# A change to a kernel

A Trainium2 kernel in raw Bass. Each change is traced through the code before it is run; then its result is given, and at the end why.

## The inputs

The reference program's inputs, by name, type and shape:

~~~text
L0_attn_a_X_embed: float32 [8, 512, 256]
L0_attn_a_Wq: float32 [256, 256]
L0_attn_a_bq: float32 [256]
L0_attn_a_Wk: float32 [256, 256]
L0_attn_a_bk: float32 [256]
L0_attn_a_Wv: float32 [256, 256]
L0_attn_a_bv: float32 [256]
L0_attn_a_Wo: float32 [256, 256]
L0_attn_a_bo: float32 [256]
L0_attn_b_W_qkv: float32 [256, 768]
L0_attn_b_b_qkv: float32 [768]
L0_attn_b_W_out: float32 [256, 256]
L0_attn_b_b_out: float32 [256]
L0_attn_b_rel_bias: float32 [513, 16]
L0_ffn_Wg: float32 [256, 8]
L0_ffn_Ws1: float32 [256, 512]
L0_ffn_Ws3: float32 [256, 512]
L0_ffn_Ws2: float32 [512, 256]
L0_ffn_We1: float32 [8, 256, 512]
L0_ffn_We3: float32 [8, 256, 512]
L0_ffn_We2: float32 [8, 512, 256]
~~~

## The kernel

This version passes the check below. Parts that the changes do not touch are left out, as marked.

~~~python
import concourse.bass as bass
from concourse import mybir
from contextlib import ExitStack
F32 = mybir.dt.float32
F32R = mybir.dt.float32r
ALU = mybir.AluOpType
ACT = mybir.ActivationFunctionType
AX = mybir.AxisListType
P = 128
D = 256
KD = D // P
HEADS = 16
DH = D // HEADS
T = 4096
TILES = T // P
EPS = 1e-5
def wait(eng, sem, value):
    if not isinstance(value, int) or value > 0:
        eng.wait_ge(sem, value)
def wait_apart(eng, sem, value):
# ... lines 21 to 28 stand in the diff
    G = 4
    EXT_COPIES = P // TILES
    SCALE = 1.0 / D
    We1, We3, We2 = experts
# ... lines 33 to 44 stand in the diff
        ident = sb("ident", [P, P])
        ident_r = sb("ident_r", [P, P], F32R)
        w_qkv = sb("w_qkv", [P, KD, 3 * D])
        w_o = sb("w_o", [P, KD, D])
# ... lines 49 to 54 stand in the diff
        rstd = sb("rstd", [P, 2])
        xn = sb("xn", [P, 2, D])
        xn_T = sb("xn_T", [P, 2, KD, P])
        qk = sb("qk", [P, 2, 2 * D])
        v_t = sb("v_t", [P, 2, D])
        parts = sb("parts", [P, 2, HEADS, 8, DH])
        qk_T = sb("qk_T", [P, 2, HT, HEADS, R], F32R)
        k_T = sb("k_T", [P, 2, HT, HEADS * R], F32R)
# ... lines 63 to 67 left out
        rs_t = sb("rs_t", [P, 2, HEADS])
# ... lines 69 to 74 left out
        S = [pb(f"s{i}") for i in range(4)]
        M = [pb(f"m{i}") for i in range(3)]
        RS = pb("rs")
# ... lines 78 to 80 left out
        w_high_ready = sem("w_high_ready")
        w_low_ready = sem("w_low_ready")
        split_stored = [sem(f"split_stored{p}") for p in range(2)]
        blank = sb("blank", [P, ROW])
# ... lines 85 to 90 stand in the diff
        ident_ready = sem("ident_ready")
        x_loaded = [sem(f"x_loaded{p}") for p in range(2)]
        stats_done = sem("stats_done")
        mv_done = sem("mv_done")
        pool_step = sem("pool_step")
        xn_ready = sem("xn_ready")
# ... lines 97 to 100 left out
        qk_ready = sem("qk_ready")
        v_ready = sem("v_ready")
        v_stored = [sem(f"v_stored{p}") for p in range(2)]
        hi_ready = sem("hi_ready")
        parts_ready = sem("parts_ready")
        t_ps = sem("t_ps")
        t_by_act = sem("t_by_act")
        t_by_dve = sem("t_by_dve")
        k_T_moved = [sem(f"k_T_moved{n}") for n in range(4)]
        s_done = sem("s_done")
        k_T_padded = sem("k_T_padded")
# ... lines 112 to 125 left out
        block = ctx.enter_context(nc.Block())
# ... lines 127 to 132 left out
        def has(i, back):
            return not isinstance(i, int) or i >= back
# ... lines 135 to 143 left out
        def _(sp):
            def load_x(j, p, h):
                tile = j % TILES if isinstance(j, int) else sp.snap(j % TILES, min_val=0, max_val=TILES - 1)
                wait(sp, xn_ready, j - 1)
                sp.dma_start(x_t[:, p, :], x_in[bass.ts(tile, P), :]).then_inc(x_loaded[p], 16)
            def store_v(j, p, h):
                wait(sp, v_ready, j + 1)
                sp.dma_start(v_d[bass.ts(j, P), :], v_t[:, p, :]).then_inc(v_stored[p], 16)
            def move_k(j, p, n):
                wait(sp, t_by_dve if n % 2 else t_by_act, 2 * j + 1 + n // 2)
                if n == 0:
                    wait(sp, s_done, 16 * (j - 1))
                sp.dma_start(k_T[0:64, p, :, n * P:(n + 1) * P].bitcast(F32),
                             qk_T[64:P, p, :, 4 * n:4 * n + 4, :].rearrange("p e c r -> p e (c r)").bitcast(F32))\
                    .then_inc(k_T_moved[n], 16)
            def post_loads(j, p, h):
# ... lines 160 to 165 left out
                sp.dma_start(v_p[:, p, :], v_d[bass.ts(j, P), :]).then_inc(post_loaded[p], 16)
                sp.dma_start(x_p[:, p, :], x_in[bass.ts(j, P), :]).then_inc(post_loaded[p], 16)
                wait(sp, rs_stored, 16 * (j + 1))
                sp.dma_start(rs_t[:, p, :], rs_d.rearrange("e (r c) -> (e r) c", c=HEADS)[bass.ts(j, P), :])\
                    .then_inc(post_loaded[p], 16)
            def store_y(j, p, h):
                wait(sp, y_ready, j + 1)
                sp.dma_start(x_out[bass.ts(j, P), :], y_t[:, p, :]).then_inc(y_stored[p], 16)
            def load_raw(j, p, h):
                fixed = isinstance(j, int)
# ... lines 176 to 180 left out
            def store_split(j, p, h):
                wait_apart(sp, w_low_ready, j + 1)
                sp.dma_start(up_d[bass.ts(h, P), :, p * WU:(p + 1) * WU], w_split[:, p, :, 0:WU].bitcast(F32))\
# ... lines 184 to 206 stand in the diff
                if has(i, 1):
                    post_loads(i - 1, 1 - p, h - 1 + p)
                if has(i, 2):
                    store_y(i - 2, p, h - 1)
                for n in range(4):
                    move_k(i + 1, 1 - p, n)
                load_raw(i + 1, 1 - p, h + p)
# ... lines 214 to 219 stand in the diff
            run(sp, step)
            post_loads(TILES - 1, 1, TILES // 2 - 1)
            store_y(TILES - 2, 0, TILES // 2 - 1)
            store_y(TILES - 1, 1, TILES // 2 - 1)
            sp.wait_ge(blanks_filled, 16 * len(token_rows))
# ... lines 225 to 227 left out
            for p in range(2):
                sp.wait_ge(split_stored[p], 2 * 16 * (TILES // 2))
                sp.wait_ge(y_stored[p], 16 * (TILES // 2))
# ... lines 231 to 252 stand in the diff
                                        ALU.subtract, ALU.mult).then_inc(xn_ready, 1)
            def split(j, p, h):
                wait(pool, qk_ready, j + 1)
                wait_apart(pool, t_ps, 4 * (j - 1))
                for m, hi, lo in ((0, slice(0, 2), slice(2, 4)), (1, slice(4, 8, 2), slice(5, 8, 2))):
                    src = qk[:, p, m * D:(m + 1) * D].rearrange("p (c x) -> p c x", x=DH).unsqueeze(1)\
                        .broadcast_to([P, 2, HEADS, DH])
                    nc.gpsimd.tensor_scalar(parts[:, p, :, hi, :].rearrange("p c a x -> p a c x").bitcast(F32R), src,
                                            1.0, None, ALU.mult)\
                        .then_inc(hi_ready, 1)
                for m, hi, lo in ((0, slice(0, 2), slice(2, 4)), (1, slice(4, 8, 2), slice(5, 8, 2))):
                    src = qk[:, p, m * D:(m + 1) * D].rearrange("p (c x) -> p c x", x=DH).unsqueeze(1)\
                        .broadcast_to([P, 2, HEADS, DH])
                    wait(pool, hi_ready, 2 * j + 1 + m)
                    nc.gpsimd.tensor_tensor(parts[:, p, :, lo, :].rearrange("p c a x -> p a c x").bitcast(F32R), src,
                                            parts[:, p, :, hi, :].rearrange("p c a x -> p a c x"), ALU.subtract).then_inc(parts_ready, 1)
            def weigh(j, p, h):
# ... lines 270 to 273 left out
                nc.gpsimd.tensor_tensor(o_t[:, p, :].rearrange("p (c x) -> p c x", x=DH),
                                        v_p[:, p, :].rearrange("p (c x) -> p c x", x=DH),
                                        rs_t[:, p, :].unsqueeze(2).broadcast_to([P, HEADS, DH]),
                                        ALU.mult).then_inc(out_ready, 1)
            def split_weights(j, p, h):
                wait(pool, raw_loaded[p], 32 * (h + 1))
                wait_apart(pool, split_stored[p], 32 * h)
                nc.gpsimd.tensor_copy(w_split[:, p, 0, :], w_raw[:, p, :]).then_inc(w_high_ready, 1)
# ... lines 282 to 293 stand in the diff
                normalise(i + 3, 1 - p, h + 1 + p)
                split(i + 2, p, h + 1)
                split_weights(i, p, h)
            run(pool, step)
# ... lines 298 to 303 stand in the diff
        def _(act):
            def copy_xn_T(j, p, h):
                wait(act, xt_ps, j + 1)
                wait(act, v_ps, j - 1)
                nc.scalar.activation(xn_T[:, p, :, :], M[XT_BANK][:, 0:D].rearrange("p (k t) -> p k t", k=KD),
                                     ACT.Copy).then_inc(xn_T_ready, 1)
            def copy_t(j, p, n):
                wait(act, t_ps, 4 * j + n + 1)
                wait(act, s_done, 16 * (j - 1))
                wait(act, k_T_moved[n], 16 * (j - 1))
                nc.scalar.activation(t_out(p, n), M[T_BANK[n]][:].rearrange("p (c e r) -> p c e r", c=4, e=HT), ACT.Copy)\
                    .then_inc(t_by_act, 1)
            def exp(i, p, g, e):
# ... lines 317 to 321 left out
                nc.scalar.activation(e_t[:, g, e, :], S[e][:], ACT.Exp, bias=shift,
                                     scale=-1.0, accum_out=den[:, g, e:e + 1]).then_inc(exp_done, 1)
            def copy_rs(j):
                wait(act, rs_done, 4 * (j + 1))
                wait(act, rs_stored, 16 * j)
                nc.scalar.activation(rs_sb[:].rearrange("p (r c) -> p r c", c=HEADS),
                                     RS[:].rearrange("p (c r) -> p r c", c=HEADS), ACT.Copy).then_inc(rs_copied, 1)
            def copy_o_T(j):
                wait(act, ot_ps, j + 1)
# ... lines 331 to 338 stand in the diff
                for s in range(16):
                    exp(i, p, s // 4, s % 4)
                    if s == ACT_OT and has(i, 2):
                        copy_o_T(i - 2)
                    if s == ACT_RS and has(i, 1):
# ... lines 344 to 346 left out
                    if s in ACT_T:
                        copy_t(i + 1, 1 - p, ACT_T[s])
# ... lines 349 to 352 left out
        @block.vector
        def _(dve):
            def statistics(j, p):
                wait(dve, x_loaded[p], 16 * (j // 2 + 1) if isinstance(j, int) else 8 * (j - p) + 16)
                wait(dve, mv_done, j)
                nc.vector.bn_stats(stats[:], x_t[:, p, :]).then_inc(stats_done, 1)
                wait(dve, stats_done, j + 1)
                wait_apart(dve, xn_ready, j - 1)
                nc.vector.bn_aggr(mean_var[:, p, :], stats[:]).then_inc(mv_done, 1)
            def add_qk(j, p):
                wait(dve, qk_ps, j + 1)
                wait(dve, parts_ready, 2 * (j - 1))
                nc.vector.tensor_tensor(qk[:, p, :], M[QK_BANK][:], b_qkv[:, 0:2 * D], ALU.add).then_inc(qk_ready, 1)
            def add_v(j, p):
                wait(dve, v_ps, j + 1)
                wait(dve, v_stored[p], 16 * (j // 2) if isinstance(j, int) else 8 * (j - p))
                nc.vector.tensor_tensor(v_t[:, p, :], M[V_BANK][:, 0:D], b_qkv[:, 2 * D:3 * D], ALU.add)\
                    .then_inc(v_ready, 1)
            def copy_t(j, p, n):
                wait(dve, t_ps, 4 * j + n + 1)
                wait(dve, s_done, 16 * (j - 1))
                wait(dve, k_T_moved[n], 16 * (j - 1))
                nc.vector.tensor_copy(t_out(p, n), M[T_BANK[n]][:].rearrange("p (c e r) -> p c e r", c=4, e=HT))\
                    .then_inc(t_by_dve, 1)
            def maximum(i, g, e):
                wait(dve, s_done, 16 * i + 4 * g + e + 1)
                nc.vector.tensor_reduce(neg_max[:, 4 * (g % 2) + e:4 * (g % 2) + e + 1], S[e][:], AX.X, ALU.min)\
                    .then_inc(max_done, 1)
            def invert(group, gp):
                wait(dve, exp_done, 4 * (group + 1))
                nc.vector.reciprocal(inv[:, gp, :], den[:, gp, :]).then_inc(inv_done, 1)
            def add_residual(j, p):
                wait(dve, wo_ps, j + 1)
# ... lines 386 to 406 stand in the diff
                    if s in DVE_INV and has(4 * i, -DVE_INV[s]):
                        invert(4 * i + DVE_INV[s], DVE_INV[s] % 4)
                    if s == DVE_Y and has(i, 2):
                        add_residual(i - 2, p)
                    if s in DVE_T:
                        copy_t(i + 1, 1 - p, DVE_T[s])
                    if s == DVE_STATS:
                        statistics(i + 3, 1 - p)
# ... lines 415 to 422 left out
        @block.tensor
        def _(pe):
            def transpose_x(j, p):
                wait(pe, xn_ready, j + 1)
                wait(pe, y_ready, j - 3)
                wait(pe, xn_T_ready, j)
                for k in range(KD):
                    last = nc.tensor.transpose(M[XT_BANK][:, k * P:(k + 1) * P], xn[:, p, k * P:(k + 1) * P], ident[:])
                last.then_inc(xt_ps, 1)
# ... lines 432 to 445 stand in the diff
                                            start=k == 0, stop=k == KD - 1)
# ... lines 447 to 457 stand in the diff
                    wait(pe, xn_T_ready, j + 2)
                for c in range(4):
                    last = nc.tensor.transpose(M[T_BANK[n]][:, c * P:(c + 1) * P].bitcast(F32R),
                                               parts[:, p, 4 * n + c, :, :].rearrange("p a x -> p (a x)")
                                               .bitcast(F32R), ident_r[:])
                last.then_inc(t_ps, 1)
# ... lines 464 to 475 stand in the diff
                last.then_inc(rs_done, 1)
            def transpose_o(j, p):
                wait(pe, out_ready, j + 1)
                if isinstance(j, int) and j >= TILES - 2:
                    wait(pe, t_by_dve, 2 * (TILES + 1))
# ... lines 481 to 484 left out
            def output(j, p):
                wait(pe, o_T_ready, j + 1)
                for k in range(KD):
# ... lines 488 to 504 stand in the diff
                        wait(pe, t_by_act, 2 * (i + 1))
                        wait(pe, t_by_dve, 2 * (i + 1))
                    if s % 4 == 0:
                        wait(pe, k_T_moved[s // 4], 16 * (i + 1))
                    scores(i, p, s // 4, s % 4)
                    if s in PE_R and has(4 * i, -PE_R[s]):
                        g = PE_R[s] % 4
                        row_sums(i, 4 * i + PE_R[s], g)
                    if s == PE_OT and has(i, 2):
                        transpose_o(i - 2, p)
                    if s == PE_WO and has(i, 2):
# ... lines 516 to 520 left out
                    if s in PE_QK:
                        project_qk(i + 2, p, PE_QK.index(s))
                    if s == PE_V:
                        project_v(i + 2, p)
# ... lines 525 to 531 left out
    nc.clear_and_free_semaphores(sems)
    nc.all_engine_barrier()
MAX_REL = 256
SEQ = 512
# ... lines 536 to 596 stand in the diff
        def sb(name, shape, dt=F32):
            return ctx.enter_context(nc.sbuf_tensor("ab_" + name, shape, dt))
        def pb(name):
            return ctx.enter_context(nc.psum_tensor("ab_" + name, [P, 512], F32))
        sems = []
        def sem(name):
            sems.append(nc.alloc_semaphore("ab_" + name))
            return sems[-1]
# ... lines 605 to 609 left out
        b_qkv = sb("b_qkv", [P, 3 * D])
        b_o = sb("b_o", [P, D])
        minus_half = sb("minus_half", [P, 1])
        toep = sb("toep", [P, HEADS, TOEP])
        x_t = sb("x_t", [P, 2, D])
        stats = sb("stats", [P, 6])
        mean_var = sb("mean_var", [P, 2, 2])
        rstd = sb("rstd", [P, 2])
        xn = sb("xn", [P, 2, D])
        xn_T = sb("xn_T", [P, 2, KD, P])
        qk = sb("qk", [P, 2 * D])
        parts = sb("parts", [P, 2, HEADS, 4, DH])
        q_T = sb("q_T", [P, HEADS // 2, SEQ], F32R)
        q_apart = sb("q_apart", [P, 2, HEADS, P], F32R)
        k_T = sb("k_T", [P, 2, HEADS // 2, SEQ], F32R)
# ... lines 625 to 634 left out
        S = [pb(f"s{i}") for i in range(3)]
# ... lines 636 to 638 left out
        w_loaded = sem("w_loaded")
        toep_loaded = [sem(f"toep_loaded{q}") for q in range(4)]
        wq_scaled = sem("wq_scaled")
        ident_zeroed = sem("ident_zeroed")
# ... lines 643 to 649 left out
        pool_step = sem("pool_step")
        xn_ready = sem("xn_ready")
# ... lines 652 to 655 left out
        qk_ready = sem("qk_ready")
        v_ready = sem("v_ready")
        hi_ready = sem("hi_ready")
        parts_ready = sem("parts_ready")
        t_ps = sem("t_ps")
        t_by_act = sem("t_by_act")
        t_by_dve = sem("t_by_dve")
# ... lines 663 to 681 left out
        block = ctx.enter_context(nc.Block())
# ... lines 683 to 690 left out
        def has(i, back):
            return not isinstance(i, int) or i >= back
# ... lines 693 to 721 left out
        def _(sp):
            def load_x(j, k):
                tile = j % N if isinstance(j, int) else sp.snap(j % N, min_val=0, max_val=N - 1)
                wait(sp, xn_ready, j - 1)
                sp.dma_start(x_t[:, k % 2, :], x_in[bass.ts(tile, P), :]).then_inc(x_loaded[k % 2], 16)
            def move_q(j, k):
                wait_apart(sp, t_by_act, 3 * j + 1)
                wait_apart(sp, t_by_dve, j + 1)
                wait_apart(sp, s_done, 16 * (j - 1))
                at = k % IB * P
                for lo in (0, 64):
                    sp.dma_start(q_apart[lo:lo + 64, k % 2, lo // 64:HEADS:2, :].bitcast(F32),
                                 q_T[lo:lo + 64, :, at:at + P].bitcast(F32)).then_inc(q_moved[k % 2], 16)
            def load_xp(i, k):
                wait(sp, y_ready, i - 1)
                sp.dma_start(x_p[:, k % 2, :], x_in[bass.ts(i, P), :]).then_inc(xp_loaded[k % 2], 16)
            def store_y(j, k):
                wait(sp, y_ready, j + 1)
                sp.dma_start(x_out[bass.ts(j, P), :], y_t[:, k % 2, :]).then_inc(y_stored[k % 2], 16)
            sp.dma_start(w_qkv[:], W_qkv.rearrange("(k p) n -> p k n", p=P)).then_inc(w_loaded, 16)
            sp.dma_start(b_qkv[:], b_qkv_d.partition_broadcast(P)).then_inc(w_loaded, 16)
            sp.dma_start(w_o[:], W_out.rearrange("(k p) n -> p k n", p=P)).then_inc(w_loaded, 16)
            sp.dma_start(b_o[:], b_out.partition_broadcast(P)).then_inc(w_loaded, 16)
# ... lines 745 to 769 left out
        def _(pool):
            unity = o_t[:, 0, 0:P]
            nc.gpsimd.memset(unity, 0.0).then_inc(ident_zeroed, 1)
            nc.gpsimd.memset(minus_half[:], -0.5).then_inc(ident_zeroed, 1)
            nc.gpsimd.memset(v_t[:], 0.0).then_inc(v_cleared, 1)
            pool.wait_ge(ident_zeroed, 2)
            nc.gpsimd.affine_select(out=unity, in_=unity, compare_op=ALU.not_equal, fill=1.0, base=0,
                                    pattern=[[-1, P]], channel_multiplier=1).then_inc(ident_ready, 1)
# ... lines 778 to 780 left out
            nc.gpsimd.memset(v_t[:].rearrange("p b i h w -> p (b i h) w")[:, :, DH:DH + 1], 1.0).then_inc(v_ones, 1)
            def normalise(j, k):
                p = k % 2
                wait_apart(pool, mv_done, j + 1)
                nc.gpsimd.tensor_scalar(rstd[:, p:p + 1], mean_var[:, p, 1:2], EPS, None, ALU.add)\
                    .then_inc(pool_step, 1)
                wait(pool, pool_step, 2 * j + 1)
                nc.gpsimd.tensor_tensor(rstd[:, p:p + 1], rstd[:, p:p + 1], minus_half[:], ALU.pow)\
                    .then_inc(pool_step, 1)
                wait(pool, pool_step, 2 * j + 2)
                wait_apart(pool, xt_ps, j - 1)
                nc.gpsimd.tensor_scalar(xn[:, p, :], x_t[:, p, :], mean_var[:, p, 0:1], rstd[:, p:p + 1],
                                        ALU.subtract, ALU.mult).then_inc(xn_ready, 1)
            def split(j):
                wait(pool, qk_ready, j + 1)
                wait_apart(pool, t_ps, 4 * (j - 1) if in_prologue(j) else 4 * j)
                for m in range(2):
                    nc.gpsimd.tensor_scalar(high_part(j, m).bitcast(F32R), unsplit(j, m), 1.0, None, ALU.mult)\
                        .then_inc(hi_ready, 1)
                if not in_prologue(j):
                    for m in range(2):
                        wait(pool, hi_ready, 2 * j + 1 + m)
                        nc.gpsimd.tensor_tensor(low_part(j, m).bitcast(F32R), unsplit(j, m), high_part(j, m),
                                                ALU.subtract).then_inc(parts_ready, 1)
# ... lines 805 to 821 left out
        def t_out(n, k):
            at, pairs = k % IB * P, slice(n % 2 * 4, n % 2 * 4 + 4)
# ... lines 824 to 838 left out
        def _(act):
# ... lines 840 to 844 left out
            def copy_t(j, k, n):
                wait(act, t_ps, 4 * j + n + 1)
                wait(act, s_done, t_out_free(j, k, n))
                nc.scalar.activation(t_out(n, k), psum_heads(M[T_BANK[n]][:]), ACT.Copy).then_inc(t_by_act, 1)
# ... lines 849 to 898 left out
        def _(dve):
            def statistics(j, k):
                wait(dve, x_loaded[k % 2], own(j, k))
                wait(dve, mv_done, j)
                nc.vector.bn_stats(stats[:], x_t[:, k % 2, :]).then_inc(stats_done, 1)
                wait(dve, stats_done, j + 1)
                wait_apart(dve, xn_ready, j - 1)
                nc.vector.bn_aggr(mean_var[:, k % 2, :], stats[:]).then_inc(mv_done, 1)
# ... lines 907 to 917 left out
            def copy_t(j, k, n):
                wait(dve, t_ps, 4 * j + n + 1)
                wait(dve, s_done, t_out_free(j, k, n))
                nc.vector.tensor_copy(t_out(n, k), psum_heads(M[T_BANK[n]][:])).then_inc(t_by_dve, 1)
            def add_bias(i, k, s):
                n = 16 * i + s
                at = SEQ - P - k % IB * P
# ... lines 925 to 1000 left out
        def _(pe):
# ... lines 1002 to 1012 left out
            def project_qk(j, k):
                wait(pe, xn_T_ready, j + 1)
                if in_prologue(j):
                    wait(pe, qk_ready, j)
                else:
                    wait(pe, t_by_act, 3 * j - 1)
                for c in range(KD):
                    last = nc.tensor.matmul(QK(j), xn_T[:, k % 2, c, :], w_qkv[:, c, 0:2 * D],
                                            start=c == 0, stop=c == KD - 1)
                last.then_inc(qk_ps, 1)
            def project_v(j, k):
                if in_prologue(j):
                    wait(pe, v_ready, j)
                else:
                    wait(pe, t_by_act, 3 * j)
                wait(pe, y_ready, j - AHEAD - 2)
                for c in range(KD):
                    last = nc.tensor.matmul(V(j), xn_T[:, k % 2, c, :], w_qkv[:, c, 2 * D:3 * D],
                                            start=c == 0, stop=c == KD - 1)
                last.then_inc(v_ps, 1)
# ... lines 1033 to 1154 left out
E = 8
TOP = 2
FF = 512
# ... lines 1158 to 1161 left out
GT = 2
PAIRS = TILES // GT
STEPS = PAIRS * KF
PAIR = GT * P
# ... lines 1166 to 1168 left out
ROW = D + TOP + 1
SLOTS = 4
SLOT_W = KD * 2 * 2 * FF + KF * 2 * D
PASSES = ((0, 0), (0, 1), (1, 0))
def up_weights(k, part, col):
    at = (k * 2 + part) * 2 * FF + col
    return slice(at, at + FF)
def up_block(k, part, col):
    at = (k * 2 + part) * 2 * FF + col
    return slice(at, at + P)
def down_weights(k, part):
    at = KD * 2 * 2 * FF + (k * 2 + part) * D
    return slice(at, at + D)
def build_ffn(nc, tag, x_in, Wg, Ws1, Ws3, Ws2, up_d, down_d, x_out, rows_d):
    with ExitStack() as ctx:
        def sb(name, shape, dt=F32):
            return ctx.enter_context(nc.sbuf_tensor(tag + name, shape, dt))
        def sem(name):
            return ctx.enter_context(nc.semaphore(tag + name))
        RX, RL = 8, 4
# ... lines 1189 to 1191 left out
        minus_half = sb("minus_half", [P, 2])
# ... lines 1193 to 1201 left out
        mean_var = sb("mean_var", [P, RX, GT, 2])
        rstd = sb("rstd", [P, RX, GT])
# ... lines 1204 to 1219 left out
        before = sb("before", [P, E, E])
# ... lines 1221 to 1252 left out
        x_t = late[:, 0:4 * ROW].rearrange("p (r n) -> p r n", r=4)
# ... lines 1254 to 1285 left out
        pool_step = sem("pool_step")
        shift_ready = sem("shift_ready")
        xn_ready = sem("xn_ready")
# ... lines 1289 to 1309 left out
        w_loaded = [sem(f"w_loaded{i}") for i in range(SLOTS)]
# ... lines 1311 to 1332 left out
        block = ctx.enter_context(nc.Block())
# ... lines 1334 to 1418 left out
        def _(pool):
# ... lines 1420 to 1423 left out
            nc.gpsimd.affine_select(out=ident[:], in_=ident[:], compare_op=ALU.not_equal, fill=1.0, base=0,
                                    pattern=[[-1, P]], channel_multiplier=1).then_inc(consts_ready, 1)
            nc.gpsimd.affine_select(out=fold[:], in_=fold[:], compare_op=ALU.not_equal, fill=1.0, base=0,
                                    pattern=[[-1, E]], channel_multiplier=1).then_inc(consts_ready, 1)
            pool.wait_ge(consts_ready, 5)
            nc.gpsimd.affine_select(out=fold[:], in_=fold[:], compare_op=ALU.not_equal, fill=1.0, base=-E,
                                    pattern=[[-1, E]], channel_multiplier=1).then_inc(consts_ready, 1)
# ... lines 1431 to 1457 left out
            def distances():
                pool.wait_ge(s_low_ready, 2 * KF)
                for h in range(2):
                    nc.gpsimd.iota(apart_i[:, h, 0:TILES * E], pattern=[[E, TILES], [1, E]], base=-P * h,
                                   channel_multiplier=-1).then_inc(earlier_step, 1)
                    nc.gpsimd.iota(apart_i[:, h, TILES * E:NW], pattern=[[1, E]], base=E * P,
                                   channel_multiplier=-1).then_inc(earlier_step, 1)
# ... lines 1465 to 1471 left out
            def triangles():
# ... lines 1473 to 1476 left out
                nc.gpsimd.affine_select(out=below[:], in_=below[:], compare_op=ALU.is_gt, fill=0.0, base=0,
                                        pattern=[[1, P]], channel_multiplier=-1).then_inc(route_consts, 1)
                nc.gpsimd.affine_select(out=before[:], in_=before[:], compare_op=ALU.is_gt, fill=0.0, base=0,
                                        pattern=[[1, E], [-1, E]], channel_multiplier=0).then_inc(route_consts, 1)
# ... lines 1481 to 1543 left out
        def _(act):
            def normalise(u):
                r = u % RX
                wait(act, shift_ready, u + 1)
                for i in range(GT):
                    last = nc.scalar.activation(xn_all[:, GT * u + i, 0:D], xn_all[:, GT * u + i, 0:D], ACT.Identity,
                                                bias=shift[:, r, i:i + 1], scale=rstd[:, r, i:i + 1])
                last.then_inc(xn_ready, 1)
# ... lines 1552 to 1626 left out
        def _(dve):
# ... lines 1628 to 1894 left out
        def _(pe):
            def transpose_tokens(u):
                wait(pe, xn_ready, u + 1)
# ... lines 1898 to 2071 left out
def build_network(nc, x, a_w, b_w, f_w, out):
    def dram(name, shape):
        return nc.dram_tensor(name, shape, F32).ap()
    x1, x2, x3 = [dram(name, (T + P, D)) for name in ("after_a", "after_f1", "after_b")]
    v_d = dram("a_values", (T + 2 * P, D))
    rs_d = dram("a_row_sums", (TILES * 4, SEQ))
    token_rows = [dram("token_rows" + n, (T + P, ROW)) for n in "12"]
    ext_d = dram("bias_rows", (HEADS, P * EXT))
    up_d = dram("experts_up", (E * D, 2, 2 * FF))
# ... lines 2081 to 2091 stand in the diff
A_NAMES = ["L0_attn_a_" + n for n in ("Wq", "bq", "Wk", "bk", "Wv", "bv", "Wo", "bo")]
B_NAMES = ["L0_attn_b_" + n for n in ("W_qkv", "b_qkv", "W_out", "b_out", "rel_bias")]
F_NAMES = ["L0_ffn_" + n for n in ("Wg", "Ws1", "Ws3", "Ws2", "We1", "We3", "We2")]
def kernel(**inputs):
# ... lines 2096 to 2103 left out
    aps = {name: nc.dram_tensor(name, a.shape, mybir.dt.from_np(a.dtype), kind="ExternalInput").ap()
# ... lines 2105 to 2110 left out
~~~

## The check

Each version is built for the chip and then run in the instruction-level simulator with its race detector on. The run must end, and the outputs must be finite and agree with the reference within bounds. A version can fail by a data race, a semaphore race, a deadlock, NaN or inf, wrong values, a read of memory that it has not written, or a refusal by the build. The simulator fills memory that was never written with NaN and refuses most reads of bytes that still belong to an earlier tile.

## Change 1, to the kernel above

~~~diff
--- before.py
+++ after.py
@@ -21,8 +21,8 @@
     wait(eng, sem, value)
     if not isinstance(value, int):
         eng.nop(nofuse=True)
-def build_attention_a(nc, x_in, Wq, bq, Wk, bk, Wv, bv, Wo, bo, x_out, v_d, rs_d, token_rows, ext_sb, ext_d,
-                      experts, up_d, down_d, sems_so_far):
+def build_attention_a(nc, x_in, Wq, bq, Wk, bk, Wv, bv, Wo, bo, x_out, v_d, rs_d, token_rows, rel_bias, ext_d,
+                      experts, up_d, down_d):
     HT = 4
     R = P // HT
     L = R * HEADS
@@ -33,12 +33,14 @@
     UP_ROWS = [w.rearrange("e d f -> (e d) f") for w in (We1, We3)]
     DOWN_ROWS = We2.rearrange("e f d -> (e f) d")
     WU, WD = FF, D
+    NR = 2 * MAX_REL + 1
+    LO = EXT // 2 - MAX_REL
     with ExitStack() as ctx:
         def sb(name, shape, dt=F32):
             return ctx.enter_context(nc.sbuf_tensor("aa_" + name, shape, dt))
         def pb(name):
             return ctx.enter_context(nc.psum_tensor("aa_" + name, [P, 512], F32))
-        sems = list(sems_so_far)
+        sems = []
         def sem(name):
             sems.append(nc.alloc_semaphore("aa_" + name))
             return sems[-1]
@@ -49,6 +51,11 @@
         b_qkv = sb("b_qkv", [P, 3 * D])
         b_o = sb("b_o", [P, D])
         minus_half = sb("minus_half", [P, 1])
+        ext_sb = sb("ext_sb", [HEADS, EXT])
+        r_t = sb("r_t", [P, NR // P, HEADS])
+        r_last = sb("r_last", [1, HEADS])
+        minus_flip = sb("minus_flip", [P, P])
+        minus_one = sb("minus_one", [1, 1])
         x_t = sb("x_t", [P, 2, D])
         stats = sb("stats", [P, 6])
         mean_var = sb("mean_var", [P, 2, 2])
@@ -85,6 +92,13 @@
         blank_ready = sem("blank_ready")
         blanks_filled = sem("blanks_filled")
         ext_stored = sem("ext_stored")
+        r_loaded = sem("r_loaded")
+        flip_zeroed = sem("flip_zeroed")
+        flip_ready = sem("flip_ready")
+        flip_ps = sem("flip_ps")
+        mid_ready = sem("mid_ready")
+        ext_ready = sem("ext_ready")
+        wqk_loaded = sem("wqk_loaded")
         w_loaded = sem("w_loaded")
         wq_scaled = sem("wq_scaled")
         ident_zeroed = sem("ident_zeroed")
@@ -184,23 +198,27 @@
                     .then_inc(split_stored[p], 16)
                 sp.dma_start(down_d[bass.ts(j, P), :, :], w_split[:, p, :, WU:WU + WD].bitcast(F32))\
                     .then_inc(split_stored[p], 16)
-            for w, part in ((Wq, 0), (Wk, 1), (Wv, 2)):
+            def load_weight(w, b, part, loaded):
                 sp.dma_start(w_qkv[:, :, part * D:(part + 1) * D], w.rearrange("(k p) n -> p k n", p=P))\
-                    .then_inc(w_loaded, 16)
-            for b, part in ((bq, 0), (bk, 1), (bv, 2)):
-                sp.dma_start(b_qkv[:, part * D:(part + 1) * D], b.partition_broadcast(P)).then_inc(w_loaded, 16)
+                    .then_inc(loaded, 16)
+                sp.dma_start(b_qkv[:, part * D:(part + 1) * D], b.partition_broadcast(P)).then_inc(loaded, 16)
+            load_x(0, 0, 0)
+            load_x(1, 1, 0)
+            load_weight(Wq, bq, 0, wqk_loaded)
+            load_weight(Wk, bk, 1, wqk_loaded)
+            load_weight(Wv, bv, 2, w_loaded)
+            load_x(2, 0, 1)
             sp.dma_start(w_o[:], Wo.rearrange("(k p) n -> p k n", p=P)).then_inc(w_loaded, 16)
             sp.dma_start(b_o[:], bo.partition_broadcast(P)).then_inc(w_loaded, 16)
-            load_x(0, 0, 0)
-            load_x(1, 1, 0)
-            load_x(2, 0, 1)
+            sp.dma_start(r_t[:], rel_bias[0:NR - 1, :].rearrange("(a p) h -> p a h", p=P)).then_inc(r_loaded, 16)
+            sp.dma_start(r_last[:], rel_bias[NR - 1:NR, :]).then_inc(r_loaded, 16)
+            for n in range(4):
+                move_k(0, 0, n)
+            store_v(0, 0, 0)
+            store_v(1, 1, 0)
             sp.wait_ge(blank_ready, 1)
             for rows_d in token_rows:
                 sp.dma_start(rows_d[T:T + P, :], blank[:]).then_inc(blanks_filled, 16)
-            store_v(0, 0, 0)
-            store_v(1, 1, 0)
-            for n in range(4):
-                move_k(0, 0, n)
             load_raw(0, 0, 0)
             def step(i, p, h):
                 load_x(i + 3, 1 - p, h + 1 + p)
@@ -214,6 +232,8 @@
                 if has(i, 1):
                     store_split(i - 1, 1 - p, h - 1 + p)
                 store_v(i + 2, p, h + 1)
+                if not has(i, 1):
+                    sp.wait_ge(ext_ready, 2)
                 sp.dma_start(ext_d.rearrange("h (p w) -> h p w", p=P)[:, bass.ts(i, EXT_COPIES), :],
                              ext_sb[:].unsqueeze(1).broadcast_to([HEADS, EXT_COPIES, ext_sb.shape[1]]))\
                     .then_inc(ext_stored, 16)
@@ -231,22 +251,22 @@
                 sp.wait_ge(v_stored[p], 16 * (TILES // 2 + 1))
         @block.gpsimd
         def _(pool):
-            nc.gpsimd.memset(blank[:], 0.0).then_inc(blank_ready, 1)
+            nc.gpsimd.memset(minus_half[:], -0.5).then_inc(ident_zeroed, 1)
             nc.gpsimd.memset(ident[:], 0.0).then_inc(ident_zeroed, 1)
-            pool.wait_ge(ident_zeroed, 1)
+            pool.wait_ge(ident_zeroed, 2)
             nc.gpsimd.affine_select(out=ident[:], in_=ident[:], compare_op=ALU.not_equal, fill=1.0, base=0,
                                     pattern=[[-1, P]], channel_multiplier=1).then_inc(ident_ready, 1)
             pool.wait_ge(ident_ready, 1)
             nc.gpsimd.tensor_copy(ident_r[:], ident[:]).then_inc(ident_ready, 1)
-            nc.gpsimd.memset(minus_half[:], -0.5).then_inc(ident_zeroed, 1)
-            pool.wait_ge(ident_zeroed, 2)
-            def normalise(j, p, h):
+            def root(j, p):
                 wait_apart(pool, mv_done, j + 1)
                 nc.gpsimd.tensor_scalar(rstd[:, p:p + 1], mean_var[:, p, 1:2], EPS, None, ALU.add)\
                     .then_inc(pool_step, 1)
                 wait(pool, pool_step, 2 * j + 1)
                 nc.gpsimd.tensor_tensor(rstd[:, p:p + 1], rstd[:, p:p + 1], minus_half[:], ALU.pow)\
                     .then_inc(pool_step, 1)
+            def normalise(j, p, h):
+                root(j, p)
                 wait(pool, pool_step, 2 * j + 2)
                 wait_apart(pool, xt_ps, j - 1)
                 nc.gpsimd.tensor_scalar(xn[:, p, :], x_t[:, p, :], mean_var[:, p, 0:1], rstd[:, p:p + 1],
@@ -282,12 +302,23 @@
                 wait_apart(pool, w_high_ready, j + 1)
                 nc.gpsimd.tensor_tensor(w_split[:, p, 1, :], w_raw[:, p, :], w_split[:, p, 0, :].bitcast(F32),
                                         ALU.subtract).then_inc(w_low_ready, 1)
-            pool.wait_ge(w_loaded, 8 * 16)
-            normalise(0, 0, 0)
-            normalise(1, 1, 0)
-            split(0, 0, 0)
+            root(0, 0)
+            root(1, 1)
+            pool.wait_ge(pool_step, 4)
+            nc.gpsimd.memset(k_T[64:P, :, :, :].rearrange("p b e c -> p (b e c)").bitcast(F32), 0.0)\
+                .then_inc(k_T_padded, 1)
+            pool.wait_ge(k_T_padded, 1)
+            nc.gpsimd.memset(minus_flip[:], 0.0).then_inc(flip_zeroed, 1)
+            nc.gpsimd.memset(minus_one[:], -1.0).then_inc(flip_ready, 1)
+            pool.wait_ge(flip_zeroed, 1)
+            nc.gpsimd.affine_select(out=minus_flip[:], in_=minus_flip[:], compare_op=ALU.not_equal, fill=-1.0,
+                                    base=-(P - 1), pattern=[[1, P]], channel_multiplier=1).then_inc(flip_ready, 1)
+            nc.gpsimd.memset(blank[:], 0.0).then_inc(blank_ready, 1)
+            pool.wait_ge(xn_ready, 2)
             normalise(2, 0, 1)
+            pool.wait_ge(parts_ready, 2)
             split(1, 1, 0)
+            pool.wait_ge(w_loaded, 4 * 16)
             def step(i, p, h):
                 if has(i, 1):
                     weigh(i - 1, 1 - p, h - 1 + p)
@@ -298,6 +329,9 @@
             weigh(TILES - 1, 1, TILES // 2 - 1)
         def t_out(p, n):
             return qk_T[:, p, :, 4 * n:4 * n + 4, :].rearrange("p e c r -> p c e r")
+        def both(a, p, m):
+            return a[:, p, m * D:(m + 1) * D].rearrange("p (c x) -> p c x", x=DH).unsqueeze(1)\
+                .broadcast_to([P, 2, HEADS, DH])
         T_BANK = [0, 2, 0, 1]
         XT_BANK, QK_BANK, V_BANK, OT_BANK, WO_BANK = 1, 2, 0, 1, 1
         @block.scalar
@@ -331,8 +365,15 @@
                 wait(act, wo_ps, j)
                 nc.scalar.activation(o_T[:], M[OT_BANK][:, 0:D].rearrange("p (k t) -> p k t", k=KD), ACT.Copy)\
                     .then_inc(o_T_ready, 1)
+            def first_high(m):
+                hi = slice(0, 2) if m == 0 else slice(4, 8, 2)
+                act.wait_ge(qk_ready, 1)
+                nc.scalar.activation(parts[:, 0, :, hi, :].rearrange("p c a x -> p a c x").bitcast(F32R),
+                                     both(qk, 0, m), ACT.Copy).then_inc(hi_ready, 1)
             copy_xn_T(0, 0, 0)
             copy_xn_T(1, 1, 0)
+            first_high(0)
+            first_high(1)
             copy_t(0, 0, 0)
             copy_t(0, 0, 2)
             def step(i, p, h):
@@ -386,21 +427,42 @@
                 wait(dve, xb_ready, j + 1)
                 wait(dve, y_stored[p], 16 * (j // 2) if isinstance(j, int) else 8 * (j - p))
                 nc.vector.tensor_tensor(y_t[:, p, :], M[WO_BANK][:, 0:D], xb[:, p, :], ALU.add).then_inc(y_ready, 1)
-            nc.vector.memset(k_T[64:P, :, :, :].rearrange("p b e c -> p (b e c)").bitcast(F32), 0.0)\
-                .then_inc(k_T_padded, 1)
-            dve.wait_ge(w_loaded, 8 * 16)
+            def first_normal(j):
+                dve.wait_ge(pool_step, 2 * j + 2)
+                nc.vector.tensor_scalar(xn[:, j, :], x_t[:, j, :], mean_var[:, j, 0:1], rstd[:, j:j + 1],
+                                        ALU.subtract, ALU.mult).then_inc(xn_ready, 1)
+            def first_low(m):
+                hi, lo = ((slice(0, 2), slice(2, 4)), (slice(4, 8, 2), slice(5, 8, 2)))[m]
+                dve.wait_ge(hi_ready, m + 1)
+                nc.vector.tensor_tensor(parts[:, 0, :, lo, :].rearrange("p c a x -> p a c x").bitcast(F32R),
+                                        both(qk, 0, m), parts[:, 0, :, hi, :].rearrange("p c a x -> p a c x"),
+                                        ALU.subtract).then_inc(parts_ready, 1)
+            statistics(0, 0)
+            statistics(1, 1)
+            first_normal(0)
+            first_normal(1)
+            dve.wait_ge(wqk_loaded, 4 * 16)
             nc.vector.tensor_scalar(w_qkv[:, :, 0:D], w_qkv[:, :, 0:D], -SCALE, None, ALU.mult).then_inc(wq_scaled, 1)
             nc.vector.tensor_scalar(b_qkv[:, 0:D], b_qkv[:, 0:D], -SCALE, None, ALU.mult).then_inc(wq_scaled, 1)
             dve.wait_ge(wq_scaled, 2)
-            statistics(0, 0)
-            statistics(1, 1)
             add_qk(0, 0)
+            first_low(0)
+            first_low(1)
+            dve.wait_ge(w_loaded, 2 * 16)
             add_v(0, 0)
+            copy_t(0, 0, 1)
+            copy_t(0, 0, 3)
             statistics(2, 0)
             add_qk(1, 1)
             add_v(1, 1)
-            copy_t(0, 0, 1)
-            copy_t(0, 0, 3)
+            dve.wait_ge(flip_ps, 1)
+            nc.vector.tensor_copy(ext_sb[:, LO + 1:LO + NR], RS[0:HEADS, 0:NR - 1]).then_inc(mid_ready, 1)
+            nc.vector.tensor_copy(ext_sb[:, 0:LO + 1], S[3][0:HEADS, 0:1].broadcast_to([HEADS, LO + 1]))\
+                .then_inc(ext_ready, 1)
+            dve.wait_ge(mid_ready, 1)
+            nc.vector.tensor_copy(ext_sb[:, LO + NR:EXT],
+                                  ext_sb[:, LO + NR - 1:LO + NR].broadcast_to([HEADS, EXT - LO - NR]))\
+                .then_inc(ext_ready, 1)
             def step(i, p, h):
                 for s in range(16):
                     maximum(i, s // 4, s % 4)
@@ -432,14 +494,14 @@
             def project_qk(j, p, k):
                 if k == 0:
                     wait(pe, xn_T_ready, j + 1)
-                    wait(pe, t_by_dve, 2 * (j - 1) + 1 if not isinstance(j, int) or j >= 2 else 0)
+                    wait(pe, t_by_dve, 2 * (j - 1) + 1)
                     wait(pe, qk_ready, j)
                 product = nc.tensor.matmul(M[QK_BANK][:], xn_T[:, p, k, :], w_qkv[:, k, 0:2 * D],
                                            start=k == 0, stop=k == KD - 1)
                 if k == KD - 1:
                     product.then_inc(qk_ps, 1)
             def project_v(j, p):
-                wait(pe, t_by_act, 2 * j if not isinstance(j, int) or j >= 2 else 0)
+                wait(pe, t_by_act, 2 * j)
                 wait(pe, v_ready, j)
                 for k in range(KD):
                     last = nc.tensor.matmul(M[V_BANK][:, 0:D], xn_T[:, p, k, :], w_qkv[:, k, 2 * D:3 * D],
@@ -447,11 +509,10 @@
                 last.then_inc(v_ps, 1)
             def transpose_parts(j, p, n):
                 wait(pe, parts_ready, 2 * (j + 1))
-                start = isinstance(j, int) and j == 0
                 if n == 0:
-                    wait(pe, v_ready, j + 1 + start)
+                    wait(pe, v_ready, j + 1)
                 elif n == 1:
-                    wait(pe, qk_ready, j + 1 + start)
+                    wait(pe, qk_ready, j + 1)
                 elif n == 2:
                     wait(pe, t_by_act, 2 * j + 1)
                 else:
@@ -464,12 +525,16 @@
             def scores(i, p, g, e):
                 n = 16 * i + 4 * g + e
                 wait(pe, exp_done, n - 3)
+                if isinstance(n, int) and n == 3:
+                    wait(pe, ext_ready, 2)
                 nc.tensor.matmul(S[e][:], k_T[:, p, e, g * P:(g + 1) * P],
                                  qk_T[:, p, e, :, :].rearrange("p c r -> p (c r)"), start=True, stop=True).then_inc(s_done, 1)
             def row_sums(i, group, g):
                 wait(pe, inv_done, group + 1)
                 if g == 0:
                     wait(pe, rs_copied, i)
+                if isinstance(group, int) and group == 0:
+                    wait(pe, mid_ready, 1)
                 for e in range(4):
                     last = nc.tensor.matmul(RS[e * R:(e + 1) * R, :], inv[:, g, e:e + 1].broadcast_to([P, R]),
                                             e_t[:, g, e, :], start=g == 0, stop=g == 3)
@@ -488,17 +553,29 @@
                     last = nc.tensor.matmul(M[WO_BANK][:, 0:D], o_T[:, k, :], w_o[:, k, :],
                                             start=k == 0, stop=k == KD - 1)
                 last.then_inc(wo_ps, 1)
+            def bias_rows():
+                pe.wait_ge(r_loaded, 2 * 16)
+                pe.wait_ge(flip_ready, 2)
+                for a in range(NR // P):
+                    at = (NR // P - 1 - a) * P
+                    nc.tensor.matmul(RS[0:HEADS, at:at + P], r_t[:, a, :], minus_flip[:], start=True, stop=True)
+                nc.tensor.matmul(S[3][0:HEADS, 0:1], r_last[:], minus_one[:], start=True, stop=True)\
+                    .then_inc(flip_ps, 1)
             pe.wait_ge(ident_ready, 2)
-            pe.wait_ge(wq_scaled, 2)
-            pe.wait_ge(k_T_padded, 1)
             transpose_x(0, 0)
             transpose_x(1, 1)
-            for j in range(2):
-                for k in range(KD):
-                    project_qk(j, j, k)
-                project_v(j, j)
+            pe.wait_ge(wq_scaled, 2)
+            for k in range(KD):
+                project_qk(0, 0, k)
+            pe.wait_ge(w_loaded, 2 * 16)
+            project_v(0, 0)
             for n in range(4):
                 transpose_parts(0, 0, n)
+            for k in range(KD):
+                project_qk(1, 1, k)
+            project_v(1, 1)
+            bias_rows()
+            pe.wait_ge(k_T_padded, 1)
             def step(i, p, h):
                 for s in range(16):
                     if s == 0:
@@ -536,61 +613,6 @@
 IB = SEQ // P
 EXT = SEQ + P - 1 + SEQ - P
 TOEP = 2 * SEQ - P
-def build_bias_rows(nc, rel_bias, ext_sb):
-    NR = 2 * MAX_REL + 1
-    LO = EXT // 2 - MAX_REL
-    with ExitStack() as ctx:
-        def sb(name, shape):
-            return ctx.enter_context(nc.sbuf_tensor("rb_" + name, shape, F32))
-        sems = []
-        def sem(name):
-            sems.append(nc.alloc_semaphore("rb_" + name))
-            return sems[-1]
-        r_t = sb("r_t", [P, NR // P, HEADS])
-        r_last = sb("r_last", [1, HEADS])
-        minus_flip = sb("minus_flip", [P, P])
-        minus_one = sb("minus_one", [1, 1])
-        flipped = ctx.enter_context(nc.psum_tensor("rb_flipped", [P, 512], F32))
-        last_ps = ctx.enter_context(nc.psum_tensor("rb_last_ps", [P, 512], F32))
-        loaded = sem("loaded")
-        zeroed = sem("zeroed")
-        flip_ready = sem("flip_ready")
-        flip_ps = sem("flip_ps")
-        mid_ready = sem("mid_ready")
-        ext_ready = sem("ext_ready")
-        block = ctx.enter_context(nc.Block())
-        @block.sync
-        def _(sp):
-            sp.dma_start(r_t[:], rel_bias[0:NR - 1, :].rearrange("(a p) h -> p a h", p=P)).then_inc(loaded, 16)
-            sp.dma_start(r_last[:], rel_bias[NR - 1:NR, :]).then_inc(loaded, 16)
-            sp.wait_ge(ext_ready, 2)
-        @block.gpsimd
-        def _(pool):
-            nc.gpsimd.memset(minus_flip[:], 0.0).then_inc(zeroed, 1)
-            nc.gpsimd.memset(minus_one[:], -1.0).then_inc(flip_ready, 1)
-            pool.wait_ge(zeroed, 1)
-            nc.gpsimd.affine_select(out=minus_flip[:], in_=minus_flip[:], compare_op=ALU.not_equal, fill=-1.0,
-                                    base=-(P - 1), pattern=[[1, P]], channel_multiplier=1).then_inc(flip_ready, 1)
-        @block.tensor
-        def _(pe):
-            pe.wait_ge(loaded, 32)
-            pe.wait_ge(flip_ready, 2)
-            for a in range(NR // P):
-                at = (NR // P - 1 - a) * P
-                nc.tensor.matmul(flipped[0:HEADS, at:at + P], r_t[:, a, :], minus_flip[:], start=True, stop=True)
-            nc.tensor.matmul(last_ps[0:HEADS, 0:1], r_last[:], minus_one[:], start=True, stop=True)\
-                .then_inc(flip_ps, 1)
-        @block.vector
-        def _(dve):
-            dve.wait_ge(flip_ps, 1)
-            nc.vector.tensor_copy(ext_sb[:, LO + 1:LO + NR], flipped[0:HEADS, 0:NR - 1]).then_inc(mid_ready, 1)
-            nc.vector.tensor_copy(ext_sb[:, 0:LO + 1], last_ps[0:HEADS, 0:1].broadcast_to([HEADS, LO + 1]))\
-                .then_inc(ext_ready, 1)
-            dve.wait_ge(mid_ready, 1)
-            nc.vector.tensor_copy(ext_sb[:, LO + NR:EXT],
-                                  ext_sb[:, LO + NR - 1:LO + NR].broadcast_to([HEADS, EXT - LO - NR]))\
-                .then_inc(ext_ready, 1)
-    return sems
 def build_attention_b(nc, x_in, W_qkv, b_qkv_d, W_out, b_out, x_out, ext_d):
     N = TILES
     with ExitStack() as ctx:
@@ -2081,11 +2103,8 @@
     down_d = dram("experts_down", (E * FF, 2, D))
     Wq, bq, Wk, bk, Wv, bv, Wo, bo = a_w
     W_qkv, b_qkv, W_out, b_out, rel_bias = b_w
-    with ExitStack() as ctx:
-        ext_sb = ctx.enter_context(nc.sbuf_tensor("ext_sb", [HEADS, EXT], F32))
-        sems_so_far = build_bias_rows(nc, rel_bias, ext_sb)
-        build_attention_a(nc, x, Wq, bq, Wk, bk, Wv, bv, Wo, bo, x1, v_d, rs_d, token_rows, ext_sb, ext_d,
-                          f_w[4:7], up_d, down_d, sems_so_far)
+    build_attention_a(nc, x, Wq, bq, Wk, bk, Wv, bv, Wo, bo, x1, v_d, rs_d, token_rows, rel_bias, ext_d,
+                      f_w[4:7], up_d, down_d)
     build_ffn(nc, "f1_", x1, *f_w[0:4], up_d, down_d, x2, token_rows[0])
     build_attention_b(nc, x2, W_qkv, b_qkv, W_out, b_out, x3, ext_d)
     build_ffn(nc, "f2_", x3, *f_w[0:4], up_d, down_d, out, token_rows[1])
~~~

### Trace

1. Hunks in order.
 - Signature: `rel_bias` replaces `ext_sb` and `sems_so_far`.
 - New names: `NR`, `LO`, and `sems = []`.
 - New SBUF: `ext_sb`, `r_t`, `r_last`, `minus_flip`, `minus_one`.
 - New semaphores: `r_loaded`, `flip_zeroed`, `flip_ready`, `flip_ps`, `mid_ready`, `ext_ready`, `wqk_loaded`.
 - SP prologue: x tiles first, weights split over `wqk_loaded` and `w_loaded`, `load_x(2, 0, 1)` before `w_o`, then the bias table, `move_k`, `store_v` and the blanks. Step 0 waits for `ext_ready`.
 - Pool: `root` is split out; the `k_T` padding, flip matrix and blank memset move here; two normalisations and the first split leave.
 - ACT: `first_high`. DVE: `first_normal`, `first_low`, new wait places and the `ext_sb` copies.
 - PE: simpler waits, `bias_rows` into `RS` and `S[3]`, a new prologue order.
 - `build_bias_rows` and its call go.

2. Space and names. NR = 513, EXT = 512+127+384 = 1023. Per partition `r_t` is 4·16·4 = 256 bytes, `r_last` 64, `minus_flip` 512 and `minus_one` 4; `ext_sb` existed already. The growth is under 1 KiB. PSUM is four S, three M and RS, eight banks; `bias_rows` reuses two of them. `EXT` and `MAX_REL` are module globals that are set before the call.

3. Does the normalisation start in order? `statistics(0, 0)` waits for `x_loaded[0]` at 16 and raises `mv_done` to 1. `root(0, 0)` waits for that and takes `pool_step` to 1, then 2; `root(1, 1)` takes it to 4. `minus_half` is written before `pool.wait_ge(ident_zeroed, 2)`. `first_normal(j)` waits for `pool_step` at 2 and at 4, so `rstd` and `mean_var` are visible.

4. Can `xn_ready` be raised by two engines at once? DVE gives 1 and 2. Pool gives 3 only after `pool.wait_ge(xn_ready, 2)`. That line also closes the reuse of `rstd[:, 0:1]`. `statistics(2, 0)` waits for `xn_ready` at 1 before overwriting `mean_var[:, 0, :]`.

5. Same question for `hi_ready` and `parts_ready`. ACT gives `hi_ready` 1 and 2. `first_low` on DVE waits for 1 and 2 and then raises `parts_ready` to 1 and 2. Pool holds at `pool.wait_ge(parts_ready, 2)` before `split(1, 1, 0)`, whose own waits are `hi_ready` at 3 and 4. Counts and order agree.

6. PE prologue, bank by bank. `transpose_x(1, 1)` waits for `xn_T_ready` at 1 for M[1]. `project_qk(0)` writes M[2] and `project_v(0)` writes M[0]. `transpose_parts` n=0 waits for `v_ready` at 1, n=1 for `qk_ready` at 1, n=2 for `t_by_act` at 1, n=3 for `xn_T_ready` at 2. `project_qk(1)` waits for `t_by_dve` at 2·0+1 = 1, which is the copy of n=1 out of M[2]. `project_v(1)` waits for `t_by_act` at 2, the copy of n=2 out of M[0]. Every bank is free when it is written.

7. Is there a cycle? DVE runs `add_qk(0)`, `first_low`, `add_v(0)`, both `copy_t`, `statistics(2)`, then `add_qk(1)`. PE reaches project 1 only after the transposes, and DVE copies n=1 and n=3 before it asks for `qk_ps` at 2. SP stops at `load_x(2, 0, 1)` for `xn_ready` 1, which needs only x tile 0 and Pool. The bias table is issued before `move_k`. Pool's blank memset waits for nothing beyond `pool_step`, `k_T_padded` and `flip_zeroed`. No cycle appears.

8. The weight loads. `load_weight(Wq, bq, 0, wqk_loaded)` and the Wk call make four DMAs, and the only printed wait is `dve.wait_ge(wqk_loaded, 4 * 16)`, the full total. That one is sound, and `wq_scaled` carries it to PE.

9. `w_loaded` receives four DMAs as well: Wv, bv, `w_o`, `b_o`, 64 in all. PE has `pe.wait_ge(w_loaded, 2 * 16)` before `project_v(0, 0)`, and DVE has `dve.wait_ge(w_loaded, 2 * 16)` before `add_v(0, 0)`. Which increments can make 32? The intent is Wv and bv. Between bv and `w_o` SP runs only `load_x(2, 0, 1)`, whose wait is `xn_ready` at 1. That is raised by `first_normal(0)`, which depends on x and Pool, not on Wv or bv. So all four DMAs can be in flight together.

10. Does sharing SP's queue order them? The Trainium skill's page "DMA: Bandwidth & Descriptors" says completion is not FIFO per issuing engine, and warns that two in-flight DMAs on one semaphore can fill each other's count. With mixed partial counts, 32 can be reached while bv or part of Wv is still moving. PE would then read `w_qkv[:, k, 2 * D:3 * D]`, or DVE `b_qkv[:, 2 * D:3 * D]`, unlanded.

11. Could another wait close it? PE's earlier waits are `ident_ready`, `xn_ready`, `xn_T_ready` and `wq_scaled`; none follows Wv. DVE's are `wqk_loaded`, `qk_ps` and `hi_ready`. Pool's `pool.wait_ge(w_loaded, 4 * 16)` comes after `split(1, 1, 0)` and gates neither reader. The removed code waited for `8 * 16`, the whole total, on Pool and DVE. The suspicion therefore stands: one wait can be met by different increments.

12. The bias rows. `bias_rows` waits for `r_loaded` at 32, the full total of two DMAs, and for `flip_ready` at 2, both raised on Pool. DVE reads RS and S[3] after `flip_ps`, raised on the last matmul; PE matmuls complete in program order. `scores` at n = 3 waits for `ext_ready` 2, and the first `row_sums` waits for `mid_ready` 1. DVE reads each bank with one PSUM input. The third copy waits for `mid_ready`.

13. The padding. Pool zeroes `k_T[64:P]` while `move_k` writes `k_T[0:64]`; the bytes are disjoint, and PE waits for `k_T_padded` before the scores. SP stores `ext_sb` after `ext_ready` 2 in step 0. How `run` peels step 0 is left out.

14. Weighing. The handovers of `xn_ready`, `hi_ready`, the PSUM banks and the bias rows are closed by printed lines. The partial wait on `w_loaded` is not. The ambiguity is in the program structure on every schedule, while stale V weights or bias are only possible. The forecast is a semaphore race at the wait for 32, ahead of a data race on the V weights.

Verdict before the run: it fails with a semaphore race (chance of passing: 17 in 100).

### Result

The version failed with a semaphore race.

~~~text
SemaphoreRace: PE (I-1395) waits for semaphore $116 aa_w_loaded >= 32, which can be met by SP (I-58) (incremented it to 16), SP (I-59) (incremented it to 32) and also by SP (I-62) (incremented it to 48), SP (I-63) (incremented it to 64): on hardware the wait may pass after either.
~~~

## Trying a fix

Steps 9 and 10 found this fault. PE I-1395 is the 32 wait before `project_v(0, 0)`; SP I-58 and I-59 are Wv and bv; I-62 and I-63 are `w_o` and `b_o`. Wv and bv need their own semaphore, also at DVE's wait, leaving Pool 32.

~~~diff
--- before.py
+++ after.py
@@ -100,4 +100,5 @@
         ext_ready = sem("ext_ready")
         wqk_loaded = sem("wqk_loaded")
+        wv_loaded = sem("wv_loaded")
         w_loaded = sem("w_loaded")
         wq_scaled = sem("wq_scaled")
@@ -207,5 +208,5 @@
             load_weight(Wq, bq, 0, wqk_loaded)
             load_weight(Wk, bk, 1, wqk_loaded)
-            load_weight(Wv, bv, 2, w_loaded)
+            load_weight(Wv, bv, 2, wv_loaded)
             load_x(2, 0, 1)
             sp.dma_start(w_o[:], Wo.rearrange("(k p) n -> p k n", p=P)).then_inc(w_loaded, 16)
@@ -319,5 +320,5 @@
             pool.wait_ge(parts_ready, 2)
             split(1, 1, 0)
-            pool.wait_ge(w_loaded, 4 * 16)
+            pool.wait_ge(w_loaded, 2 * 16)
             def step(i, p, h):
                 if has(i, 1):
@@ -449,5 +450,5 @@
             first_low(0)
             first_low(1)
-            dve.wait_ge(w_loaded, 2 * 16)
+            dve.wait_ge(wv_loaded, 2 * 16)
             add_v(0, 0)
             copy_t(0, 0, 1)
@@ -568,5 +569,5 @@
             for k in range(KD):
                 project_qk(0, 0, k)
-            pe.wait_ge(w_loaded, 2 * 16)
+            pe.wait_ge(wv_loaded, 2 * 16)
             project_v(0, 0)
             for n in range(4):
~~~

Each load semaphore now receives only the DMAs that its waits count: `wv_loaded` reaches 32, `w_loaded` reaches 32, and `wqk_loaded` stays at 64. Pool's reduced wait still covers `w_o` and `b_o`. One semaphore is added and `sem` puts it on the list to be cleared. No wait gains a dependency, so no new deadlock arises. The remaining risk is a left-out use of `w_loaded` or a second fault hidden in the reordered prologue. Chance of passing: 84 in 100.

The patched version passed the check.

The pass confirms that giving Wv and bv their own semaphore removes the reported fault. It does not cover a chip, on which the patched version was not run. The patch cures the fault and adds no order between the DMAs. It costs one semaphore and gives up no part of the change. No run tested the DVE hunk alone, and the forecast's remark on left-out uses of `w_loaded` names only a risk.

## Why change 1 failed

The message's "can be met by" rests on this rule: an increment that a wait does not count must be ordered after the wait, or after the increments that the wait counts. Those of `w_o` and `b_o` were ordered after neither. The Trainium skill's page "DMA: Bandwidth & Descriptors" states the hazard. The kernel before the change also used one semaphore, but waited for its whole total, `8 * 16`, which left no other increment to meet the wait.

A chip could be harmed: that page reports stale reads from such sharing on trn2. For this kernel, that was not run.

The trace in hindsight. The trace's forecast of a semaphore race was right. Steps 9 to 11 decided it.

Step 7 is false in "needs only x tile 0 and Pool": `first_normal(0)` runs on DVE behind `statistics(1, 1)`, which waits for x tile 1. Its "waits for nothing beyond `pool_step`, `k_T_padded` and `flip_zeroed`" omits the `mv_done`, `ident_zeroed` and `ident_ready` waits earlier in Pool's queue.

Step 11's "DVE's are `wqk_loaded`, `qk_ps` and `hi_ready`" omits `x_loaded`, `stats_done`, `mv_done`, `pool_step` and `wq_scaled`. None follows Wv, so its conclusion stands. Step 5's "whose own waits are `hi_ready` at 3 and 4" omits the wait of `split(1, 1, 0)` for `qk_ready` at 2; the counts it gives are right.

The possible stale V read goes with the repair. Step 13 left the peeling in `run` open; the patched version keeps that code and passed.

To carry over. Where a wait asks for less than the total of a semaphore, check that each increment it does not count is ordered after the wait, or after the increments it counts. Issue from one queue does not give that order, because DMAs issued there need not complete in order.
